# A change to a kernel

A Trainium2 kernel in raw Bass. Each change is traced through the code before it is run; then its result is given, and at the end why.

## The inputs

From the reference program:

~~~python
kernel_name = 'mk_dlrm_tower_d1_rec_r8_bd6c0c'
~~~

The reference program's inputs, by name, type and shape:

~~~text
dense_ctx: float32 [2048, 16]
ids: int32 [2048, 40]
tbl_0: float32 [1250, 32]
tbl_1: float32 [125000, 32]
tbl_2: float32 [125000, 32]
tbl_3: float32 [1000, 32]
tbl_4: float32 [1250, 32]
tbl_5: float32 [12500, 32]
tbl_6: float32 [12500, 32]
tbl_7: float32 [12500, 32]
tbl_8: float32 [1250, 32]
tbl_9: float32 [1250, 32]
tbl_10: float32 [12500, 32]
tbl_11: float32 [125000, 32]
tbl_12: float32 [1250, 32]
tbl_13: float32 [1000, 32]
tbl_14: float32 [1250, 32]
tbl_15: float32 [1250, 32]
tbl_16: float32 [125000, 32]
tbl_17: float32 [1000, 32]
tbl_18: float32 [1250, 32]
tbl_19: float32 [12500, 32]
tbl_20: float32 [12500, 32]
tbl_21: float32 [1000, 32]
tbl_22: float32 [12500, 32]
tbl_23: float32 [12500, 32]
tbl_24: float32 [1000, 32]
tbl_25: float32 [1250, 32]
tbl_26: float32 [1000, 32]
tbl_27: float32 [12500, 32]
tbl_28: float32 [12500, 32]
tbl_29: float32 [1250, 32]
tbl_30: float32 [12500, 32]
tbl_31: float32 [1000, 32]
tbl_32: float32 [125000, 32]
tbl_33: float32 [1250, 32]
tbl_34: float32 [1000, 32]
tbl_35: float32 [1000, 32]
tbl_36: float32 [1250, 32]
tbl_37: float32 [1250, 32]
tbl_38: float32 [1250, 32]
tbl_39: float32 [1000, 32]
W_top1: float32 [796, 512]
b_top1: float32 [512]
W_top2: float32 [512, 256]
b_top2: float32 [256]
W_top3: float32 [256, 1]
L0_rec_W: float32 [780, 32, 32]
~~~

## The kernel

This version passes the check below. Lines that stand in the diff are not repeated here, as marked.

~~~python
from contextlib import ExitStack
import numpy as np
import concourse.bass as bass
from concourse import mybir
B, F, D = 2048, 40, 32
P = 128
NB = 256
G = B // NB
T = NB // P
FC = P // D
C = F // FC
PARTS = 4
NCTX = 16
N1, N2 = 512, 256
M1, M2 = N1 // P, N2 // P
UNITS = [(ci, cj) for cj in range(C) for ci in range(cj + 1)]
NU = len(UNITS)
START = [c * (c + 1) // 2 for c in range(C + 1)]
UPB = 8
NZ = (NU + 1 + UPB - 1) // UPB
SLOTS = 5
SPLITS = 5
TILES = 2 * C + FC * (NU - C)
# ... lines 24 to 33 stand in the diff
    full = u - cj
    return 2 * cj + q if ci == cj else 2 * C + FC * full + q
def split_of(u):
    return tile_of(u, 0) // (FC * SU)
def fields_of(u, q, s):
    ci, cj = UNITS[u]
    if ci == cj:
        return FC * cj + (s + 1 + q) % FC, FC * cj + s
    return FC * ci + q, FC * cj + s
# ... lines 43 to 56 stand in the diff
        def ps(name, shape, dt):
# ... lines 58 to 75 stand in the diff
        ctx_t = sb("ctx_t", [P, NB], F32)
        w1_s = sb("w1_s", [P, NZ, N1], F32)
        w2_s = sb("w2_s", [P, M1, N2], F32)
        w3_s = sb("w3_s", [P, M2], F32)
        b1_s = sb("b1_s", [P, M1], F32)
        b2_s = sb("b2_s", [P, M2], F32)
        h1 = sb("h1", [P, M1, NB], F32)
        h2 = sb("h2", [P, M2, NB], F32)
        y_s = sb("y_s", [1, NB], F32)
# ... lines 85 to 93 stand in the diff
        gathered = [sem(f"gathered{s}") for s in range(SLOTS)]
# ... lines 95 to 107 stand in the diff
        y_ready = sem("y_ready")
        multiplied = sem("multiplied")
        reduced = sem("reduced")
        ctx_added = sem("ctx_added")
        z_copied = sem("z_copied")
        ctx_loaded = sem("ctx_loaded")
# ... lines 114 to 120 stand in the diff
                pool.wait_ge(ids_ready[c], g * 16 + 16)
                if not first or c >= SLOTS:
                    pool.wait_ge(transposed, g * C + (c - SLOTS + 1))
                pool.sem_inc(chunk_begun, 1)
                for t in range(T):
                    for f in range(FC):
                        k = t * FC + f
                        pool.indirect_dma_start(
                            out=rows[:, slot, t, f * D:(f + 1) * D], out_offset=None,
                            in_=tables[FC * c + f],
                            in_offset=bass.IndirectOffsetOnAxis(ap=idx[:, c, k:k + 1], axis=0),
                        ).then_inc(gathered[slot], 16)
        def gathered_value(g, c):
            per = 16 * T * FC
            return g * (per * C // SLOTS) + per * (c // SLOTS + 1)
        @block.gpsimd
        def _(pool):
            gather_group(pool, 0, True)
            with pool.Fori(1, G) as g:
                gather_group(pool, g, False)
        @block.sync
# ... lines 142 to 155 stand in the diff
                sp.wait_ge(gathered[c % SLOTS], gathered_value(g, c))
                sp.dma_start(idx[:, c, :], ids[:, bass.ds(g + 1, 1), c, :].rearrange("p a k -> p (a k)")).then_inc(ids_ready[c], 16)
            def load_ctx(g):
                sp.dma_start(ctx_t[0:NCTX, :], ctx[:, bass.ds(g * NB, NB)]).then_inc(ctx_loaded, 16)
# ... lines 160 to 178 stand in the diff
            sp.dma_start(w3_s[:, :], w3).then_inc(mlp_weights, 16)
            sp.dma_start(b1_s[:, :], b1).then_inc(mlp_weights, 16)
            sp.dma_start(b2_s[:, :], b2).then_inc(mlp_weights, 16)
            for c in range(C // 2, C):
                reload_ids(0, c)
            with sp.Fori(1, G - 1) as g:
                sp.wait_ge(ctx_added, g)
                load_ctx(g)
                for c in range(C // 2):
                    reload_ids(g, c)
                store_y(g - 1, bank_x_uses(g) + Y_USES)
                for c in range(C // 2, C):
                    reload_ids(g, c)
# ... lines 192 to 222 stand in the diff
            if ci == 0:
                v.wait_ge(stack_ready, g * C + (cj + 1))
            v.wait_ge(y_ready, g * NU + (p + 1))
            if p >= 2:
                v.wait_ge(reduced, g * NU + (p - 1))
            elif p == 0 and not first:
                v.wait_ge(reduced, g * NU)
            nc.vector.tensor_tensor(
# ... lines 231 to 278 stand in the diff
                a.wait_ge(multiplied, g * NU + START[c - SLOTS + 1])
            elif not young:
                a.wait_ge(multiplied, g * NU - NU + START[c + C - SLOTS + 1])
            nc.scalar.activation(x_chunk[:, c % SLOTS, :], p_x[:, 0:NB], ACT.Copy).then_inc(bank_x_read, 1)
            if not young:
# ... lines 284 to 295 stand in the diff
                nc.scalar.activation(h1[:, i, :], p_x[:, 0:NB], ACT.Relu,
                                     bias=b1_s[:, i:i + 1]).then_inc(bank_x_read, 1)
            elif i < M1 + M2:
                m = i - M1
                nc.scalar.activation(h2[:, m, :], p_x[:, 0:NB], ACT.Relu,
                                     bias=b2_s[:, m:m + 1]).then_inc(bank_x_read, 1)
            else:
# ... lines 303 to 340 stand in the diff
            scalar_group(a, G - 1, last=True)
            for i in range(PIECES):
                piece_out(a, G - 1, i, False)
        def transpose_chunk(t, n, c, bank_uses, young):
            t.wait_ge(x_low, n + 1)
            if not (young and c == 0):
# ... lines 347 to 359 stand in the diff
                t.wait_ge(stack_ready, g * C + (cj + 1))
            if first and (p == 0 or split_of(p) > max(split_of(u) for u in range(p))):
                t.wait_ge(s_placed[split_of(p)], N_PLACED)
            if p >= 2:
                t.wait_ge(multiplied, g * NU + (p - 1))
            elif p == 0 and not first:
                t.wait_ge(multiplied, g * NU)
            for q in range(n_tiles(p)):
# ... lines 368 to 383 stand in the diff
            if m == 0 and k >= 2:
                t.wait_ge(z_copied, g * NZ + (k - 1))
            elif p == 0 and not first:
                t.wait_ge(z_copied, g * NZ)
            t.wait_ge(multiplied, g * NU + (p + 1))
            for q in range(n_tiles(p)):
                begin = not any(n_tiles(u) > q for u in range(UPB * k, p))
                end = k < NZ - 1 and not any(n_tiles(u) > q for u in range(p + 1, UPB * (k + 1)))
                last = nc.tensor.matmul(p_z[D * q:D * q + D, k % 2, 0:NB], sel_s[:, m, :],
                                        prod[:, p % 2, q, :], start=begin, stop=end)
            last.then_inc(reduced, 1)
        def add_ctx(t, g):
            t.wait_ge(ctx_loaded, g * 16 + 16)
            for q in range(FC):
                last = nc.tensor.matmul(p_z[D * q:D * q + D, (NZ - 1) % 2, 0:NB], selc_s[:, q, :], ctx_t[:, :],
                                        start=False, stop=True)
            last.then_inc(ctx_added, 1)
        def dense_piece(t, g, i, bank_uses):
            if i == 0:
                t.wait_ge(z_copied, g * NZ + NZ)
            t.wait_ge(bank_x_read, bank_uses)
            if i < M1:
                for k in range(NZ):
                    last = nc.tensor.matmul(p_x[:, 0:NB], w1_s[:, k, i * P:(i + 1) * P], z[:, k, :],
                                            start=k == 0, stop=k == NZ - 1)
            elif i < M1 + M2:
                m = i - M1
                for k in range(M1):
                    last = nc.tensor.matmul(p_x[:, 0:NB], w2_s[:, k, m * P:(m + 1) * P], h1[:, k, :],
                                            start=k == 0, stop=k == M1 - 1)
            else:
                for k in range(M2):
                    last = nc.tensor.matmul(p_x[0:1, 0:NB], w3_s[:, k:k + 1], h2[:, k, :],
                                            start=k == 0, stop=k == M2 - 1)
            last.then_inc(piece_done, 1)
# ... lines 419 to 430 stand in the diff
                interact(t, g, p, first)
            reduce(t, g, NU - 2, first)
            reduce(t, g, NU - 1, first)
            add_ctx(t, g)
# ... lines 435 to 446 stand in the diff
            t.wait_ge(mlp_weights, 16 * 5)
            with t.Fori(1, G - 1) as g:
                tensor_group(t, g)
            uses = tensor_group(t, G - 1, last=True)
            for i in range(PIECES):
                dense_piece(t, G - 1, i, uses + i)
def _layouts():
    pair_of = {}
    for i in range(F):
        for j in range(i + 1, F):
            pair_of[i, j] = pair_of[j, i] = len(pair_of) // 2
    tile_pairs = np.zeros((TILES, FC), np.int64)
    z_pair = np.full(NZ * P, -1, np.int64)
    seen = set()
    for u in range(NU):
        for q in range(n_tiles(u)):
            for s in range(FC):
                pair = pair_of[fields_of(u, q, s)]
                tile_pairs[tile_of(u, q), s] = pair
                if pair not in seen:
                    seen.add(pair)
                    z_pair[(u // UPB) * P + D * q + FC * (u % UPB) + s] = pair
    for r in range(NCTX):
        z_pair[(NU // UPB) * P + D * (r // FC) + FC * (NU % UPB) + r % FC] = F * (F - 1) // 2 + r
    sel = np.zeros((P, UPB, D), np.float32)
    for s in range(FC):
        for m in range(UPB):
            sel[D * s:D * s + D, m, FC * m + s] = 1
# ... lines 475 to 485 stand in the diff
    w = w.reshape(CU, FC, FC, D, D)
    w1 = np.zeros((NZ * P, N1), np.float32)
    w1[z_pair >= 0] = a["W_top1"][z_pair[z_pair >= 0]]
    arrays = {
        "ids_in": ids,
        "ctx_in": a["dense_ctx"].T,
        "w_in": w.transpose(1, 3, 0, 2, 4).reshape(P, CU, P),
        "wt_in": w.transpose(1, 4, 0, 2, 3).reshape(P, CU, P),
        "w1_in": w1.reshape(NZ, P, N1).transpose(1, 0, 2),
        "b1_in": a["b_top1"].reshape(M1, P).T,
        "w2_in": a["W_top2"].reshape(M1, P, N2).transpose(1, 0, 2),
        "b2_in": a["b_top2"].reshape(M2, P).T,
# ... lines 498 to 503 stand in the diff
    arrays = {k: np.ascontiguousarray(v) for k, v in {**arrays, **tables}.items()}
    nc = bacc.Bacc("TRN2", target_bir_lowering=False, num_devices=1)
    aps = {k: nc.dram_tensor(k, v.shape, mybir.dt.from_np(v.dtype), kind="ExternalInput").ap()
# ... lines 507 to 513 stand in the diff
~~~

## The check

Each version is built for the chip and then run in the instruction-level simulator with its race detector on. The run must end, and the outputs must be finite and agree with the reference within bounds. A version can fail by a data race, a semaphore race, a deadlock, NaN or inf, wrong values, a read of memory that it has not written, or a refusal by the build. The simulator fills memory that was never written with NaN and refuses most reads of bytes that still belong to an earlier tile.

## Change 1, to the kernel above

~~~diff
--- before.py
+++ after.py
@@ -24,10 +24,18 @@
 CU = TILES // FC
 SU = CU // SPLITS
 PIECES = M1 + M2 + 1
-F32, BF16, I32, U32 = mybir.dt.float32, mybir.dt.bfloat16, mybir.dt.int32, mybir.dt.uint32
+NS = 16
+EXPONENT = 0x7F800000
+TINY = 2.0 ** -60
+X_EXP, S_EXP = 13, 12
+F32, F16, BF16 = mybir.dt.float32, mybir.dt.float16, mybir.dt.bfloat16
+I32, U32 = mybir.dt.int32, mybir.dt.uint32
+AX = mybir.AxisListType
 ALU, ACT = mybir.AluOpType, mybir.ActivationFunctionType
-LEAD_H, LEAD_R, LEAD_L, LEAD_T = 6, 5, 4, 3
-PIECE_AT = {1: 0, 2: 1, 4: 2, 5: 3, 6: 4, 8: 5, 9: 6}
+LEAD_S, LEAD_L, LEAD_T = 6, 4, 3
+PIECE_AT = {1: 0, 2: 1, 4: 2, 5: 3, 9: 4, 10: 5, 11: 6}
+TURN_AT = {UPB * k + 6: k for k in range(NZ - 1)} | {49: NZ - 1}
+UNDO_AT = {UPB * k + 8 - (k > 0): k for k in range(NZ - 1)} | {50: NZ - 1}
 SPLIT_AT = {-6: 0, -5: 1, 1: 2, 7: 3, 18: 4}
 def tile_of(u, q):
     ci, cj = UNITS[u]
@@ -43,14 +51,24 @@
 def n_tiles(u):
     return 2 if UNITS[u][0] == UNITS[u][1] else FC
 EARLY = sum(START[c] < LEAD_T for c in range(C))
-Y_USES = PIECES + sum(0 <= START[c] - LEAD_T <= max(PIECE_AT) for c in range(C))
-def bank_x_uses(g):
-    return g * (C + PIECES) + (EARLY - PIECES)
 def chunks_at(p, lead):
     own = [(c, False) for c in range(C) if START[c] - lead == p]
     nxt = [(c, True) for c in range(C) if START[c] - lead + NU == p]
     return own + nxt
-def build(nc, ids, ctx, w, wt, w1, b1, w2, b2, w3, sel, selc, eyef, tables, out):
+def bank_x_steps(p, first=False, last=False):
+    steps = [("chunk", c, nxt) for c, nxt in chunks_at(p, LEAD_T) if not (nxt and last)]
+    steps += [("turn", TURN_AT[p], False)] if p in TURN_AT else []
+    steps += [("undo", UNDO_AT[p], False)] if p in UNDO_AT else []
+    steps += [("dense", PIECE_AT[p], False)] if p in PIECE_AT and not first else []
+    return steps
+USES = sum(len(bank_x_steps(p)) for p in range(NU))
+Y_USES = sum(len(bank_x_steps(p)) for p in range(max(PIECE_AT) + 1))
+def bank_x_uses(g):
+    return g * USES + (EARLY - PIECES)
+def undo_use(k, first, last):
+    steps = [step for p in range(NU) for step in bank_x_steps(p, first, last)]
+    return steps.index(("undo", k, False)) + 1
+def build(nc, ids, ctx, w, wt, w1, b1, w2, b2, w3, sel, selc, sel_undo, undo_rows, eyef, tables, out):
     with ExitStack() as stack:
         def sb(name, shape, dt):
             return stack.enter_context(nc.sbuf_tensor(name, shape, dt))
@@ -58,18 +76,30 @@
             return stack.enter_context(nc.psum_tensor(name, shape, dt))
         def sem(name):
             return stack.enter_context(nc.semaphore(name))
-        s_first = sb("s_first", [P, TILES, P], BF16)
-        s_second = sb("s_second", [P, TILES, P], BF16)
-        w_sum = sb("w_sum", [P, SU, P], F32)
-        w_swapped = sb("w_swapped", [P, SU, P], F32)
-        s_h = sb("s_h", [P, 2, SU, P], BF16)
-        s_m = sb("s_m", [P, 2, SU, P], BF16)
-        s_l = sb("s_l", [P, 2, SU, P], BF16)
+        s_parts = sb("s_parts", [P, TILES, P], F16)
+        w_sum = sb("w_sum", [P, CU, P], F32)
+        w_swapped = sb("w_swapped", [P, CU, P], F32)
+        s_h = sb("s_h", [P, 2, SU, P], F16)
+        s_l = sb("s_l", [P, 2, SU, P], F16)
+        w_max = sb("w_max", [P, SPLITS + 1], F32)
+        w_max_all = sb("w_max_all", [1, 3], F32)
+        ones = sb("ones", [1, P], F32)
+        s_power = sb("s_power", [P, 1], F32)
+        s_scale = sb("s_scale", [P, 1], F32)
+        undo_rows_s = sb("undo_rows_s", [NS, 2], F32)
+        undo_scale = sb("undo_scale", [NS, 1], F32)
+        sel_undo_f = sb("sel_undo_f", [NS, NZ, P], F32)
+        sel_undo_s = sb("sel_undo_s", [NS, NZ, P], BF16)
+        x_max = sb("x_max", [P, 2, T], F32)
+        x_clamped = sb("x_clamped", [P, 2, T], F32)
+        x_power = sb("x_power", [P, T, NS], F32)
+        x_scale = sb("x_scale", [P, 2, T], F32)
+        powers_t = sb("powers_t", [NS, NB], BF16)
+        undo = sb("undo", [P, 2, NB], F32)
         idx = sb("idx", [P, C, T * FC], I32)
         rows = sb("rows", [P, SLOTS, T, P], F32)
-        parts = sb("parts", [P, 2, T * FC, PARTS, D], BF16)
-        rest = sb("rest", [P, 2, T * FC, D], F32)
-        x_stack = sb("x_stack", [P, F, NB], BF16)
+        parts = sb("parts", [P, 2, T, FC, 2, D], F16)
+        x_stack = sb("x_stack", [P, F, NB], F16)
         x_chunk = sb("x_chunk", [P, SLOTS, NB], F32)
         prod = sb("prod", [P, 2, FC, NB], F32)
         z = sb("z", [P, NZ, NB], F32)
@@ -85,9 +115,9 @@
         sel_s = sb("sel_s", [P, UPB, D], F32)
         selc_s = sb("selc_s", [P, FC, D], F32)
         eye_f = sb("eye_f", [P, P], F32)
-        eye_b = sb("eye_b", [P, P], BF16)
+        eye_h = sb("eye_h", [P, P], F16)
         p_y = ps("p_y", [P, 2, FC, NB], F32)
-        p_stack = ps("p_stack", [P, FC, NB], BF16)
+        p_stack = ps("p_stack", [P, FC, NB], F16)
         p_x = ps("p_x", [P, 512], F32)
         p_z = ps("p_z", [P, 2, 512], F32)
         ids_ready = [sem(f"ids_ready{c}") for c in range(C)]
@@ -95,13 +125,18 @@
         chunk_begun = sem("chunk_begun")
         consts = sem("consts")
         mlp_weights = sem("mlp_weights")
-        w_loaded = sem("w_loaded")
-        s_summed, s_high, s_rest, s_mid, s_parts = (sem(n) for n in
-                                                    ("s_summed", "s_high", "s_rest", "s_mid", "s_parts"))
+        w_loaded = [sem(f"w_loaded{k}") for k in range(SPLITS)]
+        wt_loaded = [sem(f"wt_loaded{k}") for k in range(SPLITS)]
+        w_maxed, w_turned, w_power_known, s_power_out, s_scaled = (
+            sem(n) for n in ("w_maxed", "w_turned", "w_power_known", "s_power_out", "s_scaled"))
+        s_summed, s_high, s_low = (sem(n) for n in ("s_summed", "s_high", "s_low"))
+        vector_step = sem("vector_step")
         s_placed = [sem(f"s_placed{k}") for k in range(SPLITS)]
         zeroed = sem("zeroed")
         eye_cast = sem("eye_cast")
-        x_high, x_rest, x_mid, x_low = (sem(n) for n in ("x_high", "x_rest", "x_mid", "x_low"))
+        x_maxed, x_scaled, x_high, x_low = (sem(n) for n in ("x_maxed", "x_scaled", "x_high", "x_low"))
+        x_clamp, x_powered = sem("x_clamp"), sem("x_powered")
+        turned, undo_made, undo_cast = (sem(n) for n in ("turned", "undo_made", "undo_cast"))
         transposed = sem("transposed")
         stack_ready = sem("stack_ready")
         bank_x_read = sem("bank_x_read")
@@ -114,7 +149,7 @@
         piece_done = sem("piece_done")
         y_stored = sem("y_stored")
         block = stack.enter_context(nc.Block())
-        N_PLACED = 16 * 6 * FC
+        N_PLACED = 16 * PARTS * FC
         def gather_group(pool, g, first):
             for c in range(C):
                 slot = c % SLOTS
@@ -142,14 +177,10 @@
         def _(sp):
             for c in range(C):
                 sp.dma_start(idx[:, c, :], ids[:, 0, c, :]).then_inc(ids_ready[c], 16)
-            def load_w(k):
-                sp.dma_start(w_sum[:, :, :], w[:, k * SU:(k + 1) * SU, :]).then_inc(w_loaded, 16)
-                sp.dma_start(w_swapped[:, :, :], wt[:, k * SU:(k + 1) * SU, :]).then_inc(w_loaded, 16)
             def place(k):
                 for q in range(FC):
-                    for dst, row, src in ((s_first, 0, s_h), (s_first, 1, s_h), (s_first, 2, s_h),
-                                          (s_first, 3, s_m), (s_second, 0, s_l), (s_second, 1, s_m)):
-                        tiles = dst[D * row:D * row + D, FC * SU * k:FC * SU * (k + 1), :]
+                    for row, src in enumerate((s_h, s_h, s_l, s_l)):
+                        tiles = s_parts[D * row:D * row + D, FC * SU * k:FC * SU * (k + 1), :]
                         sp.dma_start(tiles.rearrange("p (u q) n -> p u q n", q=FC)[:, :, q, :],
                                      src[D * q:D * q + D, k % 2, :, :]).then_inc(s_placed[k], 16)
             def reload_ids(g, c):
@@ -160,19 +191,24 @@
             def store_y(g, uses):
                 sp.wait_ge(bank_x_read, uses)
                 sp.dma_start(out[:, bass.ds(g * NB, NB)], y_s[:, :]).then_inc(y_stored, 16)
-            load_w(0)
+            for k in range(SPLITS):
+                sp.dma_start(w_sum[:, k * SU:(k + 1) * SU, :],
+                             w[:, k * SU:(k + 1) * SU, :]).then_inc(w_loaded[k], 16)
             sp.dma_start(eye_f[:, :], eyef).then_inc(consts, 16)
             sp.dma_start(sel_s[:, :, :], sel).then_inc(consts, 16)
             sp.dma_start(selc_s[:, :, :], selc).then_inc(consts, 16)
+            sp.dma_start(sel_undo_f[:, :, :], sel_undo).then_inc(consts, 16)
+            sp.dma_start(undo_rows_s[:, :], undo_rows).then_inc(consts, 16)
+            for k in range(SPLITS):
+                sp.dma_start(w_swapped[:, k * SU:(k + 1) * SU, :],
+                             wt[:, k * SU:(k + 1) * SU, :]).then_inc(wt_loaded[k], 16)
             sp.wait_ge(zeroed, 1)
             load_ctx(0)
             for k in range(SPLITS):
-                sp.wait_ge(s_parts, k + 1)
-                if k + 1 < SPLITS:
-                    load_w(k + 1)
                 if k == SPLITS - 1:
                     for c in range(C // 2):
                         reload_ids(0, c)
+                sp.wait_ge(s_low, k + 1)
                 place(k)
             sp.dma_start(w1_s[:, :, :], w1).then_inc(mlp_weights, 16)
             sp.dma_start(w2_s[:, :, :], w2).then_inc(mlp_weights, 16)
@@ -192,31 +228,81 @@
             sp.wait_ge(ctx_added, G - 1)
             load_ctx(G - 1)
             store_y(G - 2, bank_x_uses(G - 1) + Y_USES)
-            store_y(G - 1, G * (C + PIECES))
+            store_y(G - 1, G * USES)
             sp.wait_ge(y_stored, 16 * G)
+        steps = [0]
+        def in_turn(v, instruction):
+            steps[0] += 1
+            instruction.then_inc(vector_step, 1)
+            v.wait_ge(vector_step, steps[0])
+        def s_scale_step(v):
+            for k in range(SPLITS):
+                v.wait_ge(w_loaded[k], 16)
+                in_turn(v, nc.vector.tensor_reduce(w_max[:, k:k + 1],
+                                                   w_sum[:, k * SU:(k + 1) * SU, :].rearrange("p t n -> p (t n)"),
+                                                   AX.X, ALU.max, apply_absolute_value=True))
+            nc.vector.tensor_reduce(w_max[:, SPLITS:SPLITS + 1], w_max[:, 0:SPLITS], AX.X,
+                                    ALU.max).then_inc(w_maxed, 1)
+            v.wait_ge(w_turned, 1)
+            in_turn(v, nc.vector.tensor_reduce(w_max_all[:, 0:1], p_z[0:1, 1, 0:P], AX.X, ALU.max))
+            in_turn(v, nc.vector.tensor_scalar(w_max_all[:, 1:2], w_max_all[:, 0:1], TINY, None, ALU.max))
+            nc.vector.tensor_scalar(w_max_all[:, 2:3].bitcast(I32), w_max_all[:, 1:2].bitcast(I32),
+                                    EXPONENT, None, ALU.bitwise_and).then_inc(w_power_known, 1)
+            v.wait_ge(s_power_out, 1)
+            in_turn(v, nc.vector.tensor_copy(s_power[:, :], p_z[:, 1, 256:257]))
+            nc.vector.tensor_scalar(s_scale[:, :].bitcast(I32), s_power[:, :].bitcast(I32), -1.0,
+                                    float((254 + S_EXP) << 23), ALU.mult, ALU.add).then_inc(s_scaled, 1)
+            v.wait_ge(consts, 16 * 5)
+            in_turn(v, nc.vector.scalar_tensor_tensor(undo_scale[:, :], undo_rows_s[:, 0:1], s_power[0:NS, 0:1],
+                                                      undo_rows_s[:, 1:2], ALU.mult, ALU.add))
+            nc.vector.tensor_scalar(sel_undo_s[:, :, :], sel_undo_f[:, :, :], undo_scale[:, 0:1], None,
+                                    ALU.mult).then_inc(undo_cast, 1)
         def split_s_vector(v, k):
-            nc.vector.memset(s_second[2 * D:P, FC * SU * k:FC * SU * (k + 1), :]
-                             .rearrange("p t n -> p (t n)").bitcast(U32), 0).then_inc(zeroed, 1)
-            v.wait_ge(w_loaded, 32 * (k + 1))
-            nc.vector.tensor_tensor(w_sum[:, :, :], w_sum[:, :, :], w_swapped[:, :, :],
+            piece = slice(k * SU, (k + 1) * SU)
+            v.wait_ge(wt_loaded[k], 16)
+            nc.vector.tensor_tensor(w_sum[:, piece, :], w_sum[:, piece, :], w_swapped[:, piece, :],
                                     ALU.add).then_inc(s_summed, 1)
             v.wait_ge(s_high, k + 1)
-            nc.vector.tensor_tensor(w_sum[:, :, :], w_sum[:, :, :], s_h[:, k % 2, :, :],
-                                    ALU.subtract).then_inc(s_rest, 1)
-            v.wait_ge(s_mid, k + 1)
             if k >= 2:
                 v.wait_ge(s_placed[k - 2], N_PLACED)
-            nc.vector.tensor_tensor(s_l[:, k % 2, :, :], w_sum[:, :, :], s_m[:, k % 2, :, :],
-                                    ALU.subtract).then_inc(s_parts, 1)
-        def x_rest_step(v, n, c):
+            nc.vector.scalar_tensor_tensor(
+                s_l[:, k % 2, :, :].rearrange("p t n -> p (t n)"),
+                w_sum[:, piece, :].rearrange("p t n -> p (t n)"), s_scale[:, 0:1],
+                s_h[:, k % 2, :, :].rearrange("p t n -> p (t n)"), ALU.mult, ALU.subtract).then_inc(s_low, 1)
+        def x_scale_step(v, g, n, c, young, turns):
+            v.wait_ge(gathered[c % SLOTS], gathered_value(g, c))
+            if not (young and c < 2):
+                v.wait_ge(x_low, n - 1)
+            nc.vector.tensor_reduce(x_max[:, c % 2, :], rows[:, c % SLOTS, :, :], AX.X, ALU.max,
+                                    apply_absolute_value=True).then_inc(x_maxed, 1)
+            v.wait_ge(x_maxed, n + 1)
+            nc.vector.tensor_scalar(x_clamped[:, c % 2, :], x_max[:, c % 2, :], TINY, None,
+                                    ALU.max).then_inc(x_clamp, 1)
+            v.wait_ge(x_clamp, n + 1)
+            if turns is not None:
+                v.wait_ge(turned, turns)
+            nc.vector.tensor_scalar(x_power[:, :, c].bitcast(I32), x_clamped[:, c % 2, :].bitcast(I32),
+                                    EXPONENT, None, ALU.bitwise_and).then_inc(x_powered, 1)
+            v.wait_ge(x_powered, n + 1)
+            nc.vector.tensor_scalar(x_scale[:, c % 2, :].bitcast(I32), x_power[:, :, c].bitcast(I32), -1.0,
+                                    float((254 + X_EXP) << 23), ALU.mult, ALU.add).then_inc(x_scaled, 1)
+        def x_low_step(v, n, c):
             v.wait_ge(x_high, n + 1)
-            nc.vector.tensor_tensor(rest[:, c % 2, :, :],
-                                    rows[:, c % SLOTS, :, :].rearrange("p t (f d) -> p (t f) d", f=FC),
-                                    parts[:, c % 2, :, 0, :], ALU.subtract).then_inc(x_rest, 1)
-        def x_low_step(v, n, c):
-            v.wait_ge(x_mid, n + 1)
-            nc.vector.tensor_tensor(parts[:, c % 2, :, 2, :], rest[:, c % 2, :, :], parts[:, c % 2, :, 1, :],
-                                    ALU.subtract).then_inc(x_low, 1)
+            for t in range(T):
+                last = nc.vector.scalar_tensor_tensor(
+                    parts[:, c % 2, t, :, 1, :], rows[:, c % SLOTS, t, :].rearrange("p (f d) -> p f d", f=FC),
+                    x_scale[:, c % 2, t:t + 1], parts[:, c % 2, t, :, 0, :], ALU.mult, ALU.subtract)
+            last.then_inc(x_low, 1)
+        def z_out(v, g, k, first, last):
+            v.wait_ge(bank_x_read, (EARLY if first else bank_x_uses(g)) + undo_use(k, first, last))
+            if k < NZ - 1:
+                v.wait_ge(reduced, g * NU + UPB * (k + 1))
+            else:
+                v.wait_ge(ctx_added, g + 1)
+            if k == 0 and not first:
+                v.wait_ge(piece_done, g * PIECES - PIECES + M1)
+            nc.vector.tensor_tensor(z[:, k, :], p_z[:, k % 2, 0:NB], undo[:, k % 2, :],
+                                    ALU.mult).then_inc(z_copied, 1)
         def product(v, g, p, first):
             ci, cj = UNITS[p]
             nt = n_tiles(p)
@@ -231,48 +317,58 @@
                 prod[:, p % 2, 0:nt, :], p_y[:, p % 2, 0:nt, :],
                 x_chunk[:, cj % SLOTS, :].unsqueeze(1).broadcast_to([P, nt, NB]),
                 ALU.mult).then_inc(multiplied, 1)
-        def vector_prepare(v, g, p, last):
+        def turns_before(g, p):
+            k = sum(at < p for at in TURN_AT)
+            return g * NZ + k if k or not isinstance(g, int) or g else None
+        def vector_prepare(v, g, p, first, last):
             for c, nxt in chunks_at(p, LEAD_L):
                 if not (nxt and last):
                     x_low_step(v, (g + 1) * C + c if nxt else g * C + c, c)
-            for c, nxt in chunks_at(p, LEAD_R):
+            for c, nxt in chunks_at(p, LEAD_S):
                 if not (nxt and last):
-                    x_rest_step(v, (g + 1) * C + c if nxt else g * C + c, c)
+                    gg = g + 1 if nxt else g
+                    x_scale_step(v, gg, gg * C + c, c, first and not nxt, turns_before(g, p))
         def vector_group(v, g, first=False, last=False):
             for p in range(NU):
                 if first and p in SPLIT_AT:
                     split_s_vector(v, SPLIT_AT[p])
-                vector_prepare(v, g, p, last)
+                vector_prepare(v, g, p, first, last)
                 product(v, g, p, first)
+                if p % UPB == 1 and p > UPB:
+                    z_out(v, g, p // UPB - 1, first, last)
+            z_out(v, g, NZ - 1, first, last)
         @block.vector
         def _(v):
             nc.vector.memset(ctx_t[:, :], 0.0).then_inc(zeroed, 1)
-            for p in range(-LEAD_H, 0):
+            nc.vector.memset(x_power[:, :, :], 1.0).then_inc(zeroed, 1)
+            nc.vector.memset(ones[:, :], 1.0).then_inc(zeroed, 1)
+            v.wait_ge(zeroed, 3)
+            s_scale_step(v)
+            for p in range(-LEAD_S, 0):
                 if p in SPLIT_AT:
                     split_s_vector(v, SPLIT_AT[p])
-                vector_prepare(v, 0, p, False)
+                vector_prepare(v, 0, p, True, False)
             vector_group(v, 0, first=True)
             with v.Fori(1, G - 1) as g:
                 vector_group(v, g)
             vector_group(v, G - 1, last=True)
         def split_s_scalar(a, k):
             a.wait_ge(s_summed, k + 1)
+            if k == 0:
+                a.wait_ge(s_scaled, 1)
             if k >= 2:
                 a.wait_ge(s_placed[k - 2], N_PLACED)
-            nc.scalar.activation(s_h[:, k % 2, :, :], w_sum[:, :, :], ACT.Copy).then_inc(s_high, 1)
-            a.wait_ge(s_rest, k + 1)
-            nc.scalar.activation(s_m[:, k % 2, :, :], w_sum[:, :, :], ACT.Copy).then_inc(s_mid, 1)
-        def x_high_step(a, g, n, c, young):
-            a.wait_ge(gathered[c % SLOTS], gathered_value(g, c))
+            nc.scalar.activation(s_h[:, k % 2, :, :], w_sum[:, k * SU:(k + 1) * SU, :], ACT.Copy,
+                                 scale=s_scale[:, 0:1]).then_inc(s_high, 1)
+        def x_high_step(a, n, c, young):
+            a.wait_ge(x_scaled, n + 1)
             if not (young and c < 2):
                 a.wait_ge(transposed, n - 1)
-            nc.scalar.activation(
-                parts[:, c % 2, :, 0:PARTS:PARTS - 1, :],
-                rows[:, c % SLOTS, :, :].rearrange("p t (f d) -> p (t f) d", f=FC)
-                .unsqueeze(2).broadcast_to([P, T * FC, 2, D]), ACT.Copy).then_inc(x_high, 1)
-        def x_mid_step(a, n, c):
-            a.wait_ge(x_rest, n + 1)
-            nc.scalar.activation(parts[:, c % 2, :, 1, :], rest[:, c % 2, :, :], ACT.Copy).then_inc(x_mid, 1)
+            for t in range(T):
+                last = nc.scalar.activation(parts[:, c % 2, t, :, 0, :],
+                                            rows[:, c % SLOTS, t, :].rearrange("p (f d) -> p f d", f=FC),
+                                            ACT.Copy, scale=x_scale[:, c % 2, t:t + 1])
+            last.then_inc(x_high, 1)
         def transposed_out(a, g, n, c, young):
             a.wait_ge(transposed, n + 1)
             if c >= SLOTS:
@@ -284,12 +380,14 @@
                 a.wait_ge(y_ready, g * NU - NU + START[C - 1] + c + 1)
             nc.scalar.activation(x_stack[:, FC * c:FC * (c + 1), :], p_stack[:, :, :],
                                  ACT.Copy).then_inc(stack_ready, 1)
-        def z_out(a, g, k):
-            if k < NZ - 1:
-                a.wait_ge(reduced, g * NU + UPB * (k + 1))
-            else:
-                a.wait_ge(ctx_added, g + 1)
-            nc.scalar.activation(z[:, k, :], p_z[:, k % 2, 0:NB], ACT.Copy).then_inc(z_copied, 1)
+        def powers_out(a, g, k):
+            a.wait_ge(turned, g * NZ + (k + 1))
+            nc.scalar.activation(powers_t[:, :], p_x[0:NS, 0:NB], ACT.Copy).then_inc(bank_x_read, 1)
+        def undo_out(a, g, k, first):
+            a.wait_ge(undo_made, g * NZ + (k + 1))
+            if not (first and k < 2):
+                a.wait_ge(z_copied, g * NZ + (k - 1))
+            nc.scalar.activation(undo[:, k % 2, :], p_x[:, 0:NB], ACT.Copy).then_inc(bank_x_read, 1)
         def piece_out(a, g, i, young):
             a.wait_ge(piece_done, g * PIECES + (i + 1))
             if i < M1:
@@ -303,38 +401,28 @@
                 if not young:
                     a.wait_ge(y_stored, g * 16)
                 nc.scalar.activation(y_s[:, :], p_x[0:1, 0:NB], ACT.Copy).then_inc(bank_x_read, 1)
-        def scalar_prepare(a, g, p, first, last):
-            for c, nxt in chunks_at(p, LEAD_T):
-                if not (nxt and last):
-                    gg = g + 1 if nxt else g
-                    transposed_out(a, gg, gg * C + c, c, first and not nxt)
-            for c, nxt in chunks_at(p, LEAD_R):
-                if not (nxt and last):
-                    x_mid_step(a, (g + 1) * C + c if nxt else g * C + c, c)
-            for c, nxt in chunks_at(p, LEAD_H):
-                if not (nxt and last):
-                    gg = g + 1 if nxt else g
-                    x_high_step(a, gg, gg * C + c, c, first and not nxt)
-        def scalar_group(a, g, first=False, last=False, second=False):
-            for p in range(NU):
+        def scalar_group(a, g, first=False, last=False, positions=range(NU)):
+            for p in positions:
                 if first and p in SPLIT_AT:
                     split_s_scalar(a, SPLIT_AT[p])
-                scalar_prepare(a, g, p, first, last)
-                if not first and p in PIECE_AT:
-                    piece_out(a, g - 1, PIECE_AT[p], False)
-                for k in range(NZ - 1):
-                    if p == UPB * k + UPB + 1:
-                        z_out(a, g, k)
-            z_out(a, g, NZ - 1)
+                for kind, i, nxt in bank_x_steps(p, first, last):
+                    if kind == "chunk":
+                        gg = g + 1 if nxt else g
+                        transposed_out(a, gg, gg * C + i, i, first and not nxt)
+                    elif kind == "turn":
+                        powers_out(a, g, i)
+                    elif kind == "undo":
+                        undo_out(a, g, i, first)
+                    else:
+                        piece_out(a, g - 1, i, False)
+                for c, nxt in chunks_at(p, LEAD_S):
+                    if not (nxt and last):
+                        x_high_step(a, (g + 1) * C + c if nxt else g * C + c, c, first and not nxt)
         @block.scalar
         def _(a):
-            a.wait_ge(consts, 48)
-            nc.scalar.activation(eye_b[:, :], eye_f[:, :], ACT.Copy).then_inc(eye_cast, 1)
-            for p in range(-LEAD_H, 0):
-                if p in SPLIT_AT:
-                    split_s_scalar(a, SPLIT_AT[p])
-                scalar_prepare(a, 0, p, True, False)
-            scalar_group(a, 0, first=True)
+            a.wait_ge(consts, 16 * 5)
+            nc.scalar.activation(eye_h[:, :], eye_f[:, :], ACT.Copy).then_inc(eye_cast, 1)
+            scalar_group(a, 0, first=True, positions=range(-LEAD_S, NU))
             a.wait_ge(mlp_weights, 16 * 5)
             with a.Fori(1, G - 1) as g:
                 scalar_group(a, g)
@@ -347,13 +435,27 @@
                 t.wait_ge(stack_ready, n)
                 t.wait_ge(bank_x_read, bank_uses)
             for s in range(T):
+                nc.tensor.transpose(p_x[:, s * P:(s + 1) * P], rows[:, c % SLOTS, s, :], eye_f[:, :])
+            for s in range(T):
                 for f in range(FC):
-                    nc.tensor.transpose(p_stack[:, f, s * P:(s + 1) * P],
-                                        parts[:, c % 2, s * FC + f, :, :].rearrange("p a d -> p (a d)"),
-                                        eye_b[:, :])
+                    for half in range(0, P, 2 * D):
+                        last = nc.tensor.transpose(p_stack[half:half + 2 * D, f, s * P:(s + 1) * P],
+                                                   parts[:, c % 2, s, f, :, :].rearrange("p a d -> p (a d)"),
+                                                   eye_h[:, :])
+            last.then_inc(transposed, 1)
+        def turn_powers(t, g, p, bank_uses):
+            done = sum(START[c] - LEAD_S <= p for c in range(C))
+            early = sum(START[c] - LEAD_S + NU <= p for c in range(C))
+            t.wait_ge(x_powered, g * C + (done + early))
+            t.wait_ge(bank_x_read, bank_uses)
             for s in range(T):
-                last = nc.tensor.transpose(p_x[:, s * P:(s + 1) * P], rows[:, c % SLOTS, s, :], eye_f[:, :])
-            last.then_inc(transposed, 1)
+                last = nc.tensor.matmul(p_x[0:NS, s * P:(s + 1) * P], x_power[:, s, :], eye_f[:, :],
+                                        start=True, stop=True)
+            last.then_inc(turned, 1)
+        def lay_out_undo(t, k, bank_uses):
+            t.wait_ge(bank_x_read, bank_uses)
+            nc.tensor.matmul(p_x[:, 0:NB], sel_undo_s[:, k, :], powers_t[:, :],
+                             start=True, stop=True).then_inc(undo_made, 1)
         def interact(t, g, p, first):
             ci, cj = UNITS[p]
             if ci == 0:
@@ -368,16 +470,13 @@
                 tile = tile_of(p, q)
                 if ci != cj:
                     x_i = x_stack[:, FC * ci + q, :]
-                    nc.tensor.matmul(p_y[:, p % 2, q, :], s_first[:, tile, :], x_i, start=True, stop=False)
-                    last = nc.tensor.matmul(p_y[:, p % 2, q, :], s_second[:, tile, :], x_i,
-                                            start=False, stop=True)
+                    last = nc.tensor.matmul(p_y[:, p % 2, q, :], s_parts[:, tile, :], x_i,
+                                            start=True, stop=True)
                 else:
-                    for weights, begin in ((s_first, True), (s_second, False)):
-                        for s in range(FC):
-                            x_i = x_stack[:, fields_of(p, q, s)[0], :]
-                            last = nc.tensor.matmul(p_y[D * s:D * s + D, p % 2, q, :],
-                                                    weights[:, tile, D * s:D * s + D], x_i,
-                                                    start=begin, stop=not begin)
+                    for s in range(FC):
+                        x_i = x_stack[:, fields_of(p, q, s)[0], :]
+                        last = nc.tensor.matmul(p_y[D * s:D * s + D, p % 2, q, :],
+                                                s_parts[:, tile, D * s:D * s + D], x_i, start=True, stop=True)
             last.then_inc(y_ready, 1)
         def reduce(t, g, p, first):
             k, m = p // UPB, p % UPB
@@ -419,12 +518,15 @@
         def tensor_group(t, g, first=False, last=False):
             uses = EARLY if first else bank_x_uses(g)
             for p in range(NU):
-                for c, nxt in chunks_at(p, LEAD_T):
-                    if not (nxt and last):
-                        transpose_chunk(t, (g + 1) * C + c if nxt else g * C + c, c, uses, False)
-                        uses = uses + 1
-                if not first and p in PIECE_AT:
-                    dense_piece(t, g - 1, PIECE_AT[p], uses)
+                for kind, i, nxt in bank_x_steps(p, first, last):
+                    if kind == "chunk":
+                        transpose_chunk(t, (g + 1) * C + i if nxt else g * C + i, i, uses, False)
+                    elif kind == "turn":
+                        turn_powers(t, g, p, uses)
+                    elif kind == "undo":
+                        lay_out_undo(t, i, uses)
+                    else:
+                        dense_piece(t, g - 1, i, uses)
                     uses = uses + 1
                 if p >= 2:
                     reduce(t, g, p - 2, first)
@@ -435,12 +537,18 @@
             return uses
         @block.tensor
         def _(t):
-            t.wait_ge(consts, 48)
+            t.wait_ge(consts, 16 * 5)
+            t.wait_ge(w_maxed, 1)
+            nc.tensor.matmul(p_z[0:1, 1, 0:P], w_max[:, SPLITS:SPLITS + 1], eye_f[:, :],
+                             start=True, stop=True).then_inc(w_turned, 1)
+            t.wait_ge(w_power_known, 1)
+            nc.tensor.matmul(p_z[:, 1, 256:257], ones[:, :], w_max_all[:, 2:3],
+                             start=True, stop=True).then_inc(s_power_out, 1)
             t.wait_ge(eye_cast, 1)
-            t.wait_ge(zeroed, 2)
+            t.wait_ge(undo_cast, 1)
             uses = 0
-            for p in range(-LEAD_H, 0):
-                for c, _nxt in chunks_at(p, LEAD_T):
+            for p in range(-LEAD_S, 0):
+                for _kind, c, _nxt in bank_x_steps(p, first=True):
                     transpose_chunk(t, c, c, uses, True)
                     uses += 1
             tensor_group(t, 0, first=True)
@@ -475,11 +583,20 @@
     selc = np.zeros((P, FC, D), np.float32)
     for r in range(NCTX):
         selc[r, r // FC, FC * (NU % UPB) + r % FC] = 1
-    return tile_pairs, z_pair, sel, selc
+    sel_undo = np.zeros((NS, NZ, P), np.float32)
+    for u in range(NU):
+        for q in range(FC):
+            first = D * q + FC * (u % UPB)
+            sel_undo[UNITS[u][0], u // UPB, first:first + FC] = 1
+            sel_undo[C, NU // UPB, D * q + FC * (NU % UPB):D * q + FC * (NU % UPB) + FC] = 1
+    undo_rows = np.zeros((NS, 2), np.float32)
+    undo_rows[:C, 0] = 2.0 ** -(X_EXP + S_EXP)
+    undo_rows[C:, 1] = 1
+    return tile_pairs, z_pair, sel, selc, sel_undo, undo_rows
 def kernel(**inputs):
     import concourse.bacc as bacc
     from concourse.bass_utils import run_bass_kernel_spmd
-    tile_pairs, z_pair, sel, selc = _layouts()
+    tile_pairs, z_pair, sel, selc, sel_undo, undo_rows = _layouts()
     a = {k: np.asarray(v) for k, v in inputs.items()}
     ids = a["ids"].reshape(G, T, P, C, FC).transpose(2, 0, 3, 1, 4).reshape(P, G, C, T * FC)
     w = a["L0_rec_W"][tile_pairs]
@@ -498,6 +615,8 @@
         "w3_in": a["W_top3"].reshape(M2, P).T,
         "sel_in": sel,
         "selc_in": selc,
+        "sel_undo_in": sel_undo,
+        "undo_rows_in": undo_rows,
         "eye_in": np.eye(P, dtype=np.float32),
     }
     tables = {f"table{f}_in": a[f"tbl_{f}"] for f in range(F)}
@@ -507,7 +626,8 @@
            for k, v in arrays.items()}
     out = nc.dram_tensor("y_out", (1, B), F32, kind="ExternalOutput").ap()
     build(nc, aps["ids_in"], aps["ctx_in"], aps["w_in"], aps["wt_in"], aps["w1_in"], aps["b1_in"],
-          aps["w2_in"], aps["b2_in"], aps["w3_in"], aps["sel_in"], aps["selc_in"], aps["eye_in"],
+          aps["w2_in"], aps["b2_in"], aps["w3_in"], aps["sel_in"], aps["selc_in"], aps["sel_undo_in"],
+          aps["undo_rows_in"], aps["eye_in"],
           [aps[f"table{f}_in"] for f in range(F)], out)
     r = run_bass_kernel_spmd(nc, [arrays], core_ids=[0])
     return r.results[0]["y_out"].reshape(B, 1)
~~~

### Trace

1. Hunks in order.
 - Constants: `LEAD_S, LEAD_L, LEAD_T = 6, 4, 3`, new `PIECE_AT`, `TURN_AT`, `UNDO_AT`; fp16 parts.
 - `bank_x_steps`, `USES`, `Y_USES`, `undo_use`: one list of uses of `p_x`.
 - Buffers: `s_parts` replaces `s_first`/`s_second`; full-size `w_sum`, `w_swapped`; new scale, power and undo tiles; `p_stack` becomes F16.
 - Semaphores: per-split `w_loaded`, `wt_loaded`; new `x_powered`, `turned`, `undo_made`, `vector_step` and others.
 - SP: all weight loads up front, four placements per q, the `store_y` count.
 - Vector: `s_scale_step`, `x_scale_step`, `x_low_step`, and `z_out` moved here from Scalar.
 - Scalar: scaled high parts, `powers_out`, `undo_out`.
 - Tensor: half-height transposes, `turn_powers`, `lay_out_undo`, a single matmul per tile, a startup prologue.
 - Host: `sel_undo`, `undo_rows`.

2. Numbers. C=10, FC=4, NU=55, NZ=7, G=8, T=2, SU=10, CU=50. START = 0,1,3,6,10,15,21,28,36,45,55. Chunk positions with lead 3: -3,-2,0,3,7,12,18,25,33,42, and next-group chunks 0,1 at 52,53. With lead 6: -6,-5,-3,0,4,9,15,22,30,39, and next-group chunks 0,1,2 at 49,50,52. `TURN_AT` keys: 6,14,22,30,38,46,49. `UNDO_AT` keys: 8,15,23,31,39,47,50. USES = 10+7+7+7 = 31, EARLY = 2.

3. Space. Does SBUF still fit? `s_parts` is 51200 bytes and the two `w_` tiles 51200. `s_h` and `s_l` take 10240, against the old 102400 for `s_first`/`s_second`, 10240 for the `w_` tiles and 15360 for three part tiles. The new scale and undo tiles add about 9 KB and `parts` shrinks while `rest` goes. The total falls. PSUM is 4 banks for `p_y`, 1 for `p_stack`, 1 for `p_x`, 2 for `p_z`: exactly 8. It fits.

4. Startup order. Vector waits `w_loaded[k]`, reduces, and increments `w_maxed`. Tensor, after `consts` 80, computes `p_z[0:1, 1, 0:P]` with K=128, M=1, N=128. Vector reads it and raises `w_power_known`. Tensor then multiplies `ones` [1,128] by `w_max_all[:, 2:3]` [1,1] into column 256. Is any of this circular? SP issues all five constant loads before its only early wait, `zeroed` at 1, which the first memset meets. `ones` is covered by `v.wait_ge(zeroed, 3)` ahead of `w_power_known`. Tensor goes on only after `undo_cast`, which follows Vector's read of `p_z`. Closed.

5. Layout and values. `place` gives rows h,h,l,l of S; the transposes at half 0 and 64 give x rows h,l,h,l, so one K=128 matmul sums all four products. The x scale's biased exponent is 254+13-(127+e) = 140-e, so scaled x is below 2·2^13 = 16384. S sums two weights, so it is below 4·2^12 = 16384. Both fit fp16. The undo row is `UNITS[u][0]`, the chunk used as `x_i`, while `x_chunk` is unscaled; the factor 2^-25 times both powers is right. The context row uses column 10 of `x_power`, which the memset leaves at 1.0. Each transpose has even, unit-step 2-byte output that starts on a 4-byte boundary, the case in which the Trainium skill (PSUM) says that elements land at their own addresses. Values close.

6. Bank-x counts. Group 0 adds 31-7 = 24 to the early 2, giving 26, which equals `bank_x_uses(1)` = 31+2-7. The last group begins at 7·31-5 = 212, has 29 steps and then 7 pieces, ending at 248 = `G * USES`. `powers_t` is rewritten only after `turned` k+1, which Tensor raises after a bank-x wait that includes the undo read of k. `undo` slot reuse waits on `z_copied` at g·7+k-1. Closed.

7. `x_power` reuse. Vector writes column c after `v.wait_ge(turned, turns)`, turns counting keys strictly below p. Tensor's turn at p waits
 `t.wait_ge(x_powered, g * C + (done + early))`,
 where `done` counts lead-6 positions at or below p and `early` counts `START[c] - LEAD_S + NU <= p`. At p=6, g=0: done = 5 (chunks 0 to 4), early = 0, value 5; Vector raises the fifth at position 4. At p=22: done = 8, including the step at 22 itself, whose own wait covers only earlier turns. Ordered both ways.

8. Does the write at 49 overwrite a needed column? Next-group chunk 0 is written at 49, before turn 6 reads. Bank 6 holds units 48 to 54, with ci 3 to 9, so column 0 is unused there. Harmless. In group 0 the wait is 0+10+1 = 11; Vector has three from the prologue, seven for chunks 3 to 9, and next-group chunk 0 at position 49: 11. It is met. In group 3 it is 41: likewise met.

9. Last group, g=7, p=49: is the value still reachable? Tensor runs `tensor_group(t, G - 1, last=True)`. `bank_x_steps(49, first, last)` drops only chunks marked nxt, so ("turn", 6, False) remains. `turn_powers(t, g, p, uses)` receives no `last`, so done = 10 and early = 1 (0-6+55 = 49 <= 49). The wait is `x_powered >= 70 + 11 = 81`.

10. Increments of `x_powered`: the only one is in `x_scale_step`, once per call. Vector's last group runs `if not (nxt and last):` and so skips next-group chunks 0, 1 and 2. Total: 3 in the prologue, 10 in group 0, 10 in each of groups 1 to 6, 7 in the last group: 3+10+60+7 = 80. No other engine increments it. The value 81 never arrives.

11. Effect. Tensor stops at position 49 of group 7. Units 49 to 54 are never computed, so Vector stops at `y_ready`, Scalar at `turned` 56, and SP at `store_y(G - 1, G * USES)`. SP needs 248 bank-x reads and the dense pieces of the last group never run. The queues wait for ever.

12. Does something fail earlier? `z_out` for k=0 waits `piece_done` g·7-7+4, four pieces done by position 5 while it runs at 9. Chunk 2's first steps at -3 need `x_low` 1 and `transposed` 1; chunk 0's `x_low` is at -4 and its transpose at -3, and Scalar takes its output before `x_high` of chunk 2. `s_h` and `s_l` slots are guarded by `s_placed[k - 2]`. `z_out` takes one PSUM input, as VectorE requires. The int immediate for `bitwise_and` on I32 views matches raw-bit mode as the Trainium skill (DVE scalar operands) gives it. No earlier fault is visible.

13. Weighing. The layout, scales and slot orders hold; seven groups run through. The wait of 81 on a semaphore that reaches only 80 is certain on every schedule. Forecast: the run hangs in the last group at Tensor's final turn.

Verdict before the run: it deadlocks (chance of passing: 3 in 100).

### Result

The version deadlocked.

~~~text
DeadlockException: Deadlock detected!
simulate(): machine quiescent with 6 timeline(s) still parked — deadlock:
  The program has branches, so an instruction said to be still to come may never run.
  Core 0: PE is stuck at I-5396 (EventSemaphore, just before kernel.py:452): x_powered (Sem149) is 80 and must be >= 81. Everything found on this core that adds to it has run; DVE I-2014 (TensorScalarPtr, kernel.py:284) is the last in program order.
  Core 0: PL is stuck at I-5539 (EventSemaphore): barrier_Pool_Activation_PE_DVE_SP_gather (Sem96) is 0 and must be >= 4. SP I-5536 (Drain, just after kernel.py:193) would add 1, but comes 2 instructions after I-853, where SP is stuck; 3 more instructions would add to it.
  Core 0: SP is stuck at I-853 (DMACopy, kernel.py:193): bank_x_read (Sem155) is 239 and must be >= 248. ACT I-2596 (Activation, kernel.py:385) would add 1, but ACT is stuck at it; 8 more instructions would add to it.
  Core 0: DVE is stuck at I-2055 (EventSemaphore, just before kernel.py:316): y_ready (Sem156) is 434 and must be >= 435. PE I-5408 (Matmult, kernel.py:473) would add 1, but comes 10 instructions after I-5396, where PE is stuck; 5 more instructions would add to it.
  Core 0: ACT is stuck at I-2596 (Activation, kernel.py:385): turned (Sem150) is 55 and must be >= 56. PE I-5398 (Matmult, kernel.py:452) would add 1, but comes 2 instructions after I-5396, where PE is stuck.
~~~

## Trying a fix

Steps 9 and 10 found it: PE's `x_powered (Sem149) is 80 and must be >= 81` is their sum, 70 + 10 + 1 against 80 increments. `turn_powers` has to learn `last` and count no next-group chunk there; the other waits parked behind it need no edit.

~~~diff
--- before.py
+++ after.py
@@ -444,7 +444,7 @@
                                                    eye_h[:, :])
             last.then_inc(transposed, 1)
-        def turn_powers(t, g, p, bank_uses):
+        def turn_powers(t, g, p, bank_uses, last_group):
             done = sum(START[c] - LEAD_S <= p for c in range(C))
-            early = sum(START[c] - LEAD_S + NU <= p for c in range(C))
+            early = 0 if last_group else sum(START[c] - LEAD_S + NU <= p for c in range(C))
             t.wait_ge(x_powered, g * C + (done + early))
             t.wait_ge(bank_x_read, bank_uses)
@@ -523,5 +523,5 @@
                         transpose_chunk(t, (g + 1) * C + i if nxt else g * C + i, i, uses, False)
                     elif kind == "turn":
-                        turn_powers(t, g, p, uses)
+                        turn_powers(t, g, p, uses, last)
                     elif kind == "undo":
                         lay_out_undo(t, i, uses)
~~~

In group 7 the turn at 49 now waits for 70 + 10 = 80, which Vector reaches with chunk 9 at position 39. Other groups keep their counts, so the order against next-group chunk 0 stays. No space is added. Bank-x reads can then go from 239 to 248 and release `store_y`. The remaining risk is the accuracy of the two fp16 parts, or a race in the tail, neither of which the deadlocked run could show. Chance of passing: 88 in 100.

The patched version passed the check.

The pass confirms the count: with 80 awaited, Tensor's last turn and the dense pieces behind it complete, and the outputs agree within the bounds, so accuracy and the tail hold in the simulator; the patched version was not run on a chip. The patch cures the fault: it takes out of the awaited count the increment that the last group does not make. It gives up no overlap and no part of the change.

## Why change 1 failed

A wait above the sum of all increments that can reach its semaphore never ends; the code's own count decides this, and the run bears it out. Before the change, next-group steps and their waits were dropped together in the last group, and no turn counted them.

A chip would hang too (not run); the Trainium skill on debugging hangs lists unsatisfiable semaphore waits among the usual causes.

The trace in hindsight. The forecast before the first run was right, by the true cause: steps 9 and 10 decided it, and step 11's stops match the message.

Step 6 is false in "includes the undo read of k": undo k follows turn k (8 after 6, 15 after 14), so the bank-x wait of turn k covers the undo read of k-1. That is the one needed, so its conclusion stands. The wait on `z_copied` that step 6 names for the `undo` slots does not by itself cover k=0: it asks for 7g-1, while slot 0 was last read by `z_out` for k=6 of the group before. Tensor's `t.wait_ge(z_copied, g * NZ + NZ)` in dense piece 0, at position 1, comes before its undo at 8 and gives that order.

Step 1's "a single matmul per tile" holds only where `ci != cj`; a diagonal tile has `for s in range(FC)`, four. Its "all weight loads up front" holds only for `w` and `wt`; the loads counted by `mlp_weights` still follow `place(k)`.

The result confirms that seven groups ran through. The patched version leaves the scales and layout as they are, and its pass bears out step 5's values for the simulator. Step 5's remark on 2-byte output concerns the transposes into `p_stack`; those into `p_x` are fp32.

To carry over. When a wait's count includes work done ahead for the next group, recount it for the last group, where the producer skips that work, and compare it with the total of increments.
